# A change to a kernel

A Trainium2 kernel in raw Bass. Each change is traced through the code before it is run; then its result is given, and at the end why.

## The inputs

From the reference program:

~~~python
kernel_name = 'mk_lm_tower_d2_tok_ids256_r4_019969'
~~~

The reference program's inputs, by name, type and shape:

~~~text
x: int32 [64, 256]
L0_tok_emb_2: float32 [125000, 64]
L0_tok_emb_3: float32 [125000, 64]
L0_tok_emb_4: float32 [125000, 64]
L0_attn_kw1: float32 [64, 64]
L0_attn_kb1: float32 [64]
L0_attn_kw2: float32 [32, 64]
L0_attn_kb2: float32 [32]
L0_attn_qw1: float32 [64, 64]
L0_attn_qb1: float32 [64]
L0_attn_qw2: float32 [32, 64]
L0_attn_qb2: float32 [32]
L0_attn_vw: float32 [64, 64]
L0_attn_vb: float32 [64]
L0_ffn_W_gat: float32 [64, 16]
L0_ffn_att_src: float32 [4, 4]
L0_ffn_att_dst: float32 [4, 4]
L0_ffn_b_gat: float32 [16]
L0_ffn_ln_gamma: float32 [16]
L0_ffn_ln_beta: float32 [16]
L0_ffn_W1: float32 [4, 64, 128]
L0_ffn_b1: float32 [4, 128]
L0_ffn_W2: float32 [4, 128, 64]
L0_ffn_b2: float32 [4, 64]
L0_ffn_edge_index: int32 [2, 262144]
L1_attn_W_qkv: float32 [192, 64]
L1_attn_b_qkv: float32 [192]
L1_attn_kln_w: float32 [16, 1, 4]
L1_attn_kln_b: float32 [16, 1, 4]
L1_attn_vln_w: float32 [16, 1, 4]
L1_attn_vln_b: float32 [16, 1, 4]
L1_attn_W_proj: float32 [64, 64]
L1_attn_b_proj: float32 [64]
L1_ffn_attention_mask: float32 [8, 1, 1, 1024]
L1_ffn_wr: float32 [64, 1]
L1_ffn_br: float32 [1]
L1_ffn_w1: float32 [64, 256]
L1_ffn_b1: float32 [256]
L1_ffn_w2: float32 [256, 64]
L1_ffn_b2: float32 [64]
~~~

## The kernel

This version passes the check below. Parts that the changes do not touch are left out, as marked.

~~~python
from contextlib import ExitStack
import concourse.bass as bass
from concourse import mybir
ALU = mybir.AluOpType
ACT = mybir.ActivationFunctionType
AX = mybir.AxisListType
F32 = mybir.dt.float32
BF16 = mybir.dt.bfloat16
I32 = mybir.dt.int32
U32 = mybir.dt.uint32
P = 128
B, T, D = 64, 256, 64
M = B * T
TILES = M // P
# ... lines 15 to 17 left out
ST = 4
SB = ST // 2
SLOTS = TILES // ST
TURNS = SLOTS // 2
SN = ST * P
# ... lines 23 to 29 left out
EXPERTS, HEADS = 4, 4
HID = 2 * D
KEY_BASE = 1 << 29
ROW = 24
# ... lines 34 to 36 left out
KEEP = T // 2 - 1
# ... lines 38 to 43 left out
CONST, CONST_N = columns([
    ("ident", 128), ("causal", 384), ("fold", 1), ("sin_scale", 1),
    ("sin_bias", 1), ("eps", 1), ("iota", 128), ("bit_sign", 7), ("before", 128), ("embed", 512),
# ... lines 47 to 49 left out
WEIGHT, WEIGHT_N = columns([
    ("k_w1", 128), ("q_w1", 128), ("k_w2", 128), ("q_w2", 128), ("v_w", 128), ("k_b1", 1), ("q_b1", 1), ("k_b2", 1), ("q_b2", 1), ("v_b", 64),
# ... lines 52 to 57 left out
class Chain:
    def __init__(self, eng, sem):
        self.eng, self.sem, self.base, self.n = eng, sem, 0, 0
    def step(self, ins):
        ins.then_inc(self.sem, 1)
        self.n += 1
    def settle(self):
        self.eng.wait_ge(self.sem, self.base + self.n)
# ... lines 66 to 70 left out
    def end(self, turns):
        assert self.n == self.per_turn, (self.n, self.per_turn)
        self.base, self.n = 0, self.start + turns * self.per_turn
def pause(eng, sem, value, spent):
    eng.wait_ge(sem, value)
    eng.sem_inc(spent, 1)
# ... lines 77 to 87 left out
def exact_rows(do, v, to, row, part, rest, kept, C):
    for n in range(3):
        do(v.tensor_copy(to, row if n == 0 else rest))
        do(v.tensor_copy(part, to))
        do(v.tensor_tensor(rest, row if n == 0 else rest, part, ALU.subtract))
        if n == 0:
            do(v.tensor_scalar(kept, part, C("ident")[:, 0:1], None, ALU.mult))
        else:
            do(v.scalar_tensor_tensor(out=kept, in0=part, scalar=C("ident")[:, n:n + 1], in1=kept, op0=ALU.mult, op1=ALU.add))
# ... lines 97 to 111 left out
def ln_root(nc, mem, act, s_sums, s_root):
    act.wait_ge(s_sums, 1)
    nc.scalar.activation(mem["rstd"][:], mem["rstd"][:], ACT.Sqrt, scale=1.0 / D, bias=mem["C"]("eps")).then_inc(s_root, 1)
def ln_finish(nc, mem, dve, s_sums, s_root):
    dve.sem_inc(s_sums, 1)
    dve.wait_ge(s_root, 1)
    nc.vector.reciprocal(mem["rstd"][:], mem["rstd"][:])
def staggered(eng, step, stages, chain=None, per_turn=0):
    def edge(n):
        step([n - s if 0 <= n - s < SLOTS else None for s in range(stages)], n % 2)
    first = stages + (stages % 2)
    for n in range(first):
        edge(n)
    turns = (SLOTS - first) // 2
    with eng.Fori(0, turns) as i:
        if chain is not None:
            chain.turn(i, per_turn)
        for r in range(2):
            step([i * 2 + (first + r - s) for s in range(stages)], r)
        if chain is not None:
            chain.end(turns)
    for n in range(SLOTS, SLOTS + stages - 1):
# ... lines 134 to 141 left out
BLOCKS = 8
SIDES = TILES // BLOCKS
ROWS_T = CHUNKS * PC
ET = 2
EN = ET * P
ESLOTS = TILES // ET
pool_cols = lambda t: t.rearrange("p (n c) -> p n c", c=CH)[:, :, 0:GC]
# ... lines 149 to 156 stand in the diff
    with ExitStack() as ctx:
        sb = lambda name, shape, dt=F32: ctx.enter_context(nc.sbuf_tensor("fr_" + name, shape, dt))
        ps = lambda name, shape: ctx.enter_context(nc.psum_tensor("fr_" + name, shape, F32))
        sems = []
        def sem(name):
            sems.append(ctx.enter_context(nc.semaphore("fr_" + name)))
            return sems[-1]
        low = hash_space[0:B]
        triple = lambda ap: ap.rearrange("b (n t) -> b n t", n=3)
        hashes, quot, quotf = triple(low[:, 0:3 * T]), triple(low[:, 3 * T:6 * T].bitcast(I32)), triple(low[:, 6 * T:9 * T])
        idf, idi = low[:, 9 * T:10 * T + 3], low[:, 10 * T + 4:11 * T + 4].bitcast(I32)
        rows = sb("rows", [P, TILES, 3], I32)
        ring = sb("ring", [P, RINGS, 3, ST, D])
        ends = late[:, 0:2 * COLS].rearrange("p (two c) -> p two c", two=2)
# ... lines 171 to 175 left out
        x0, x1 = sb("x0", [P, 2, SB, D]), sb("x1", [P, ST, D])
        xt = sb("xt", [P, T])
        hid, u, phi = sb("hid", [P, 2, T]), sb("u", [P, 2, T]), sb("phi", [P, 2, T])
        val, sm = sb("val", [P, 2, SB, D]), sb("sm", [P, SB, 384])
        junk, spare = sb("junk", [P, 2, ST, D]), sb("spare", [P, 1])
        away, var, std = (sb(n, [P, 2, TILES]) for n in ("away", "var", "std"))
        wx, wide = sb("wx", [P, 2, ROW]), sb("wide", [P, 2, 16])
        tab = sb("tab", [P, TILES, ROW])
        rest = sb("rest", [P, BLOCKS, 4, 16])
        turned = ps("turned", [P, COLS])
        p_a, p_b, p_c, p_d = (ps("p" + n, [P, 512]) for n in "abcd")
        idx_t = p_a[:, 0:6 * B].rearrange("p (n b) -> p n b", b=B)
        p_emb, p_xt, p_x1, p_tab = p_a[:, 0:T], p_a[:, T:], p_a[:, 0:T], p_a[:, T:T + ST * ROW]
        p_hid, p_ph = (p[:].rearrange("p (kq t) -> p kq t", kq=2) for p in (p_b, p_c))
        p_sc = (p_b, p_c)
        p_v, p_o = p_d[:, 0:T], p_d[:, T:]
        out_p = p_o.rearrange("p (t d) -> p t d", d=D)
        s_const, s_ids, s_edges, s_weights = sem("const"), sem("ids"), sem("edges"), sem("weights")
        s_dve, s_act, s_hash, s_idx_t, s_rows, s_iota = sem("dve"), sem("act"), sem("hash"), sem("idxt"), sem("rows"), sem("iota")
        s_landed = [sem("landed%d" % r) for r in range(RINGS)]
        s_turn_go, s_turned = sem("turngo"), sem("turned")
        s_tops, s_tops_back, s_sorted = sem("tops"), sem("topsback"), sem("sorted")
        s_tops_w, s_low_w, s_keys, s_tab_w = sem("topsw"), sem("loww"), sem("keys"), sem("tabw")
        s_emb, s_ev, s_std0, s_std1, s_x0, s_x1, s_xt_p, s_xt, s_x1_p, s_x1t, s_wx = (
            sem(n) for n in ("emb", "ev", "std0", "std1", "x0", "x1", "xtp", "xt", "x1p", "x1t", "wx"))
        s_hid_p, s_hid, s_v, s_val, s_ph, s_u, s_fold, s_phi, s_sc, s_sm, s_out, s_res, s_tab_p, s_tab = (
            sem(n) for n in ("hidp", "hid", "v", "val", "ph", "u", "fold", "phi", "sc", "sm", "out", "res", "tabp", "tab"))
        ident = C("ident")
        kept = {"k": keys, "t": tops}
        slot = lambda s: slice(s * ST, s * ST + ST)
# ... lines 206 to 212 stand in the diff
        @block.sync
        def _(sp):
            sp.dma_start(idi, ids).then_inc(s_ids, 16)
            sp.dma_start(c[:], consts).then_inc(s_const, 16)
            sp.dma_start(ends, edges.rearrange("two (p c) -> p two c", p=P)).then_inc(s_edges, 16)
            sp.dma_start(w[:], weights).then_inc(s_weights, 16)
            def store(s):
                sp.wait_ge(s_tab, s + 1)
                sp.dma_start(table_dram.rearrange("(t p) r -> p t r", p=P)[:, slot(s)], tab[:, slot(s)]).then_inc(s_tab_w, 16)
# ... lines 222 to 233 left out
            for s in range(24, SLOTS):
                store(s)
            sp.wait_ge(s_tab_w, 16 * SLOTS)
            sp.wait_ge(s_keys, 16)
        @block.gpsimd
        def _(pool):
            nc.gpsimd.iota(nodes, pattern=[[-1, COLS]], base=EDGES - 1, channel_multiplier=-COLS).then_inc(s_iota, 1)
            pool.wait_ge(s_rows, 1)
            for s in range(SLOTS):
# ... lines 243 to 245 left out
                for n in range(3):
                    for t in range(ST):
                        pool.indirect_dma_start(
                            out=ring[:, r, n, t, :], out_offset=None, in_=tables[n],
                            in_offset=bass.IndirectOffsetOnAxis(ap=rows[:, s * ST + t, n:n + 1].bitcast(U32), axis=0),
                        ).then_inc(s_landed[r], 16)
        @block.scalar
        def _(act):
# ... lines 254 to 256 left out
            def one_set():
                ch.step(a.activation(spare[:], C("zero"), ACT.Silu)); ch.settle()
            def evict(s):
                act.wait_ge(s_emb, s + 1)
                for t in range(ST):
                    at = (t % 2) * P + (t // 2) * D
                    ins = a.activation(h[:, s * ST + t], p_emb[:, at:at + D], ACT.Copy, accum_out=away[:, 0, s * ST + t:s * ST + t + 1])
                    if t == ST - 1:
                        ins.then_inc(s_ev, 1)
                act.wait_ge(s_ev, s + 1)
            def squares(s, ln):
                ch.step(a.activation(away[:, ln, slot(s)], away[:, ln, slot(s)], ACT.Copy, scale=-1.0 / D)); ch.settle()
                for t in range(ST):
                    col = slice(s * ST + t, s * ST + t + 1)
                    ch.step(a.activation(junk[:, ln, t], h[:, s * ST + t], ACT.Square, bias=away[:, ln, col], accum_out=var[:, ln, col]))
                ch.settle()
            def root(s, ln):
# ... lines 274 to 288 stand in the diff
                if is_slot(s):
                    act.wait_ge(s_xt_p, s + 1)
                    a.activation(xt[:], p_xt, ACT.Copy).then_inc(s_xt, 1)
# ... lines 292 to 299 stand in the diff
                        ins = a.activation(h[:, before * ST + t], out_p[:, t], ACT.Copy, accum_out=away[:, 1, before * ST + t:before * ST + t + 1])
# ... lines 301 to 321 stand in the diff
            v = nc.vector
            ch.step(v.memset(idf[:, 0:3], 0.0))
            dve.wait_ge(s_ids, 16)
            ch.step(v.tensor_copy(idf[:, 3:], idi))
            ch.settle()
            for n in range(3):
                power = float(PRIME ** (n + 1) % VOCAB)
                earlier = idf[:, 3:] if n == 0 else hashes[:, n - 1, :]
                ch.step(v.scalar_tensor_tensor(out=hashes[:, n, :], in0=idf[:, 2 - n:2 - n + T], scalar=power, in1=earlier, op0=ALU.mult, op1=ALU.add))
# ... lines 331 to 339 left out
            v.tensor_copy(rows[:].rearrange("p (b two) n -> p n two b", two=2),
                          idx_t.rearrange("p (n two) b -> p n two b", two=2)).then_inc(s_rows, 1)
# ... lines 342 to 352 left out
            turns = [0]
            done = [0]
            at = [0]
            def score_weights():
                dve.wait_ge(s_weights, 16)
                gat = W("w_gat").rearrange("p (two f) -> p two f", two=2)
                ch.step(v.tensor_copy(wx[:, :, 0:16], gat))
                for n, name in enumerate(("att_src", "att_dst")):
                    ch.step(v.tensor_tensor(wide[:], gat, repeat(W(name), 2), ALU.mult)); ch.settle()
                    ch.step(v.tensor_reduce(wx[:, :, 16 + 4 * n:20 + 4 * n], wide[:].rearrange("p two (h e) -> p two h e", e=EXPERTS), AX.X, ALU.add)); ch.settle()
                dve.sem_inc(s_wx, 1)
            def normed(s, ln):
                dve.wait_ge((s_std0, s_std1)[ln], s + 1)
                ch.step(v.reciprocal(std[:, ln, slot(s)], std[:, ln, slot(s)])); ch.settle()
                for t in range(ST):
                    col = slice(s * ST + t, s * ST + t + 1)
                    to = x1[:, t] if ln else x0[:, t % 2, t // 2]
                    ins = v.tensor_scalar(to, h[:, s * ST + t], away[:, ln, col], std[:, ln, col], ALU.add, ALU.mult)
                ins.then_inc((s_x0, s_x1)[ln], 1)
            def split(j):
                tiles = slice(j * 32, j * 32 + 32)
                block_rows = tab[:, tiles, 0:16].rearrange("p (h k) f -> p k h f", k=BLOCKS)
                part = lambda n: parts[:, n, :, j * 64:j * 64 + 64].rearrange("p k (h f) -> p k h f", f=16)
                dve.wait_ge(s_tab, j * 8 + 8)
                ch.step(v.tensor_copy(part(0), block_rows)); ch.settle()
                ch.step(v.tensor_tensor(rest[:], block_rows, part(0), ALU.subtract)); ch.settle()
                ch.step(v.tensor_copy(part(1), rest[:])); ch.settle()
# ... lines 380 to 406 stand in the diff
            def exchange(arr, step, lo_from=None):
                pairs = lambda t: t.rearrange("p (n two d) -> p n two d", two=2, d=step)
                a = pairs(kept[arr][now[0]])
                left, right = a[:, :, 0, :], a[:, :, 1, :]
                o = pairs(kept[arr][1 - now[0]])
                if lo_from is not None:
                    left = pairs(lo_from)[:, :, 0, :]
                    ch.step(v.tensor_copy(right, pairs(lo_from)[:, :, 1, :]))
                    ch.settle()
                ch.step(v.tensor_tensor(o[:, :, 0, :], left, right, ALU.min))
                ch.step(v.tensor_tensor(o[:, :, 1, :], left, right, ALU.max))
                ch.settle()
                now[0] = 1 - now[0]
                if arr == "k":
                    done[0] += 1
                    between(done[0])
            def turn(arr):
                turns[0] += 1
                dve.sem_inc(s_turn_go, 1)
                if arr == "k":
                    between(done[0] + 0.8)
                dve.wait_ge(s_turned, turns[0])
                return turned[:, 0:COLS if arr == "k" else P]
# ... lines 430 to 452 left out
            for k in range(1, 19):
# ... lines 454 to 456 left out
                elif k <= 10:
# ... lines 458 to 460 left out
                elif k == 11:
                    negate(cur[:, 0:COLS // 2], C("bit_sign")[:, 0:1])
                    negate(cur[:, COLS // 2:], C("flip")[:, 0:1])
                elif k < 18:
# ... lines 465 to 478 left out
            dve.sem_inc(s_sorted, 1)
# ... lines 480 to 483 left out
            dve.sem_inc(s_sorted, 1)
            src, side, keep, starts, drop, hi, lo = (mem[n] for n in ("src", "side", "keep", "starts", "drop", "hi", "lo"))
            few = tmp[:, 0:ROWS_T].rearrange("p (n c) -> p n c", c=PC)
            def prepare(part):
                if part == 0:
# ... lines 489 to 495 left out
                if part == 1:
# ... lines 497 to 499 left out
                if part == 2:
                    ch.step(v.tensor_scalar(tmp, key, 14, 1, ALU.logical_shift_right, ALU.bitwise_and)); ch.settle()
                    ch.step(v.tensor_copy(keep, tmp)); ch.settle()
                    ch.step(v.tensor_scalar(starts, keep, -1.0, 1.0, ALU.mult, ALU.add)); ch.settle()
                    ch.step(v.tensor_scalar(drop, starts, -BIG, None, ALU.mult))
                    ch.step(v.tensor_reduce(mem["has_start"][:], starts, AX.X, ALU.max))
                    ch.step(v.tensor_copy(mem["first_keep"][:], keep[:, 0:1]))
                    ch.step(v.memset(mem["zeros"][:], 0.0))
            ready = 0
            while at[0] < STEPS * 3:
# ... lines 510 to 516 stand in the diff
                prepare(ready)
                ready += 1
            split(3)
            ch.settle()
        @block.tensor
        def _(pe):
            pe.wait_ge(s_const, 16)
            pe.wait_ge(s_hash, 1)
            for n in range(3):
                for half in range(2):
                    mm = pe.transpose(idx_t[:, n * 2 + half, :], hashes[:, n, half * P:half * P + P], ident[0:B, 0:B])
            mm.then_inc(s_idx_t, 1)
            turns = [0]
            def turn(arr, buffer):
                turns[0] += 1
                pe.wait_ge(s_turn_go, turns[0])
                for b in range((COLS if arr == "k" else P) // P):
                    mm = pe.transpose(turned[:, b * P:b * P + P], kept[arr][buffer][:, b * P:b * P + P], ident)
                mm.then_inc(s_turned, 1)
            def turn_at(stages):
                done, nth = 0, 0
                for n, (arr, top) in enumerate(PHASES[:-1]):
                    extra = 1 if n == 18 else 0
                    if top > 11:
                        for first in (0, top - 7):
                            if nth == turns[0] and done + first <= stages:
                                turn(arr, (done + first + extra) % 2)
                            nth += 1
                    done += top
                for n in range(2):
                    if nth + n == turns[0] and stages > STAGES_OF_SORT:
                        turn("t", n)
# ... lines 549 to 558 stand in the diff
                        mm = pe.matmul(p_emb[:, half * P:half * P + P], scale,
                                       ring[:, r, n].rearrange("p (b two) d -> p two b d", two=2)[:, half], start=(n == 0), stop=(n == 2))
                mm.then_inc(s_emb, 1)
# ... lines 562 to 586 stand in the diff
                        k, q = (phi[b * D:b * D + D, kq] for kq in range(2))
# ... lines 588 to 625 stand in the diff
    with ExitStack() as ctx:
        sb = lambda name, shape, dt: ctx.enter_context(nc.sbuf_tensor(name, shape, dt))
        sem = lambda name: ctx.enter_context(nc.semaphore("es_" + name))
        ps = lambda name, shape: ctx.enter_context(nc.psum_tensor(name, shape, F32))
        C, W, xts, parts = mem["C"], mem["W"], mem["xts"], mem["parts"]
        src, side, keep, starts, drop, hi, lo, within = (mem[n] for n in ("src", "side", "keep", "starts", "drop", "hi", "lo", "within"))
        away = sb("es_away", [P, 2, PC * P], F32)
        hot = sb("es_hot", [P, 2, 2, OH, P], BF16)
        pick = sb("es_pick", [P, 2, 2, BLOCKS, 4 * P], BF16)
        turned = pick[:, 0, 1].rearrange("p k n -> p (k n)").bitcast(F32)[:, 0:5 * P]
# ... lines 636 to 638 left out
        row0 = sb("es_row0", [P, ROW], F32)
        got = sb("es_got", [P, 2, CH, ROW], F32)
# ... lines 641 to 646 left out
        st = sb("es_st", [P, 2, CH + 1, ROW], F32)
        hid, y = sb("ex_hid", [P, 2, EN], F32), sb("ex_y", [P, ET, EXPERTS * D], F32)
        counts, iota = ps("es_counts", [P, 512])[:, 0:P], ps("es_iota", [P, 512])[:, 0:P]
        p_hid, p_y = ps("ex_phid", [P, 2, EN]), ps("ex_py", [P, ET, EXPERTS * D])
        p_got = ps("es_pgot", [P, PAIRS, 512])
        s_hid_p, s_hid, s_y_p, s_y, s_y_out = (sem(n) for n in ("hidp", "hid", "yp", "y", "yout"))
        s_dve, s_act, s_first, s_row0, s_diff, s_ex, s_state, s_spent, s_hot, s_used = (
            sem(n) for n in ("dve", "act", "first", "row0", "diff", "ex", "state", "spent", "hot", "used"))
        s_turned_p, s_turned, s_rows, s_pick, s_got_p, s_taken = (
            sem(n) for n in ("turnedp", "turned", "rows", "pick", "gotp", "taken"))
        s_landed, s_free, s_stored, s_away = ([sem(n + "0"), sem(n + "1")] for n in ("landed", "free", "stored", "away"))
# ... lines 658 to 660 left out
        def _(sp):
            states = state_dram.rearrange("(p c) r -> p c r", p=P)
            for r in range(2):
                sp.sem_inc(s_stored[r], 16)
            sp.sem_inc(s_y_out, 16)
            def load(n, r):
                sp.dma_start(away[:, r], rows[bass.ds(n, 1), :].broadcast_to([P, PC * P])).then_inc(s_away[r], 16)
            sp.wait_ge(s_turned, 2)
            by_block = sorted_keys[0:4 * P * P].rearrange("(b c p) -> c b p", b=4, p=P)
            sp.dma_start(by_block, turned[:, 0:4 * P].rearrange("c (b p) -> c b p", p=P)).then_inc(s_rows, 16)
            sp.dma_start(sorted_keys[4 * P * P:ROWS_T * P].rearrange("(c p) -> c p", p=P), turned[0:ROWS_T - 4 * P, 4 * P:5 * P]).then_inc(s_rows, 16)
# ... lines 672 to 705 left out
        def _(act):
# ... lines 707 to 710 left out
            a.activation(turned[:, 0:4 * P], p_turned[:, 0:4 * P], ACT.Copy).then_inc(s_turned, 1)
            a.activation(turned[0:last, 4 * P:5 * P], p_turned[0:last, 4 * P:5 * P], ACT.Copy).then_inc(s_turned, 1)
            def squares(r, half):
                for k in range(BLOCKS):
                    a.activation(pick[:, r, half, k], away[:, r, half * 4 * P:half * 4 * P + 4 * P], ACT.Square, bias=C("away")[:, k:k + 1]).then_inc(s_act, 1)
            def ones(nth, r, half):
                pause(act, s_act, nth * BLOCKS, s_spent)
                a.activation(pick[:, r, half], pick[:, r, half], ACT.Relu, scale=-1.0, bias=C("ones")).then_inc(s_pick, 1)
            act.wait_ge(s_rows, 32)
            for n in range(2):
                act.wait_ge(s_away[n], 16)
                for half in range(2):
                    squares(n, half)
                    ones(n * 2 + half + 1, n, half)
            def turn(i, with_experts, picks=2):
                for r in range(2):
                    c = i * 2 + r
                    if r < picks:
                        pause(act, s_away[r], i * 16 + 32, s_spent)
                        pause(act, s_got_p, c * PAIRS + 2, s_spent)
                        squares(r, 0)
                    if with_experts:
                        pause(act, s_hid_p, c * EXPERTS + 2, s_spent)
                        for n in range(2):
                            a.activation(hid[:, n], p_hid[:, n], ACT.Gelu, bias=W("e_b1")[:, n:n + 1]).then_inc(s_hid, 1)
# ... lines 736 to 739 left out
                    if with_experts:
                        pause(act, s_hid_p, c * EXPERTS + 4, s_spent)
                        for n in range(2):
                            pause(act, s_y_p, c * EXPERTS + n + 1, s_spent)
                            a.activation(hid[:, n], p_hid[:, n], ACT.Gelu, bias=W("e_b1")[:, n + 2:n + 3]).then_inc(s_hid, 1)
                    if r < picks:
                        pause(act, s_got_p, c * PAIRS + 4, s_spent)
                        squares(r, 1)
# ... lines 748 to 758 left out
        def _(pe):
            pe.wait_ge(s_first, 1)
            pe.matmul(counts, hot[:, 0, 0, 0, :], hot[:, 0, 1, 0, :], start=True, stop=False, skip_group_check=True).then_inc(s_used, 2)
            for b in range(5):
                n = min(P, ROWS_T - b * P)
                mm = pe.transpose(p_got[:].rearrange("p q n -> p (q n)")[0:n, b * P:b * P + P], within[:, b * P:b * P + n], C("ident"))
            mm.then_inc(s_turned_p, 1)
            def pair(n, r, q, first=False):
# ... lines 767 to 770 left out
                for c in range(2):
                    at = (q % 2) * 2 + c
                    for k in range(BLOCKS):
                        for part in range(3):
# ... lines 775 to 777 left out
            def expert(c, n):
# ... lines 779 to 781 left out
                mm.then_inc(s_hid_p, 1)
# ... lines 783 to 792 left out
            pe.wait_ge(s_turned, 2)
            pe.sem_inc(s_y, 1)
# ... lines 795 to 829 left out
            pe.matmul(counts, hot[:, 0, 0, 0, :], mem["zeros"][:], start=False, stop=True, skip_group_check=True).then_inc(s_used, 1)
        @block.vector
        def _(dve):
# ... lines 833 to 837 left out
            dve.sem_inc(s_first, 1)
# ... lines 839 to 845 left out
            def take(n, r, q):
                pause(dve, s_got_p, n * PAIRS + q + 1, s_spent)
                ch.step(v.tensor_tensor(prod[:], p_got[:, q].rearrange("p (c h f) -> p c h f", c=2, f=16), spread(own[:, 2 * q:2 * q + 2, :], 16), ALU.mult)); ch.settle()
                dve.sem_inc(s_taken, 1)
# ... lines 850 to 866 left out
            def turn(i, takes=2):
                for r in range(2):
# ... lines 869 to 900 left out
                    dve.sem_inc(s_free[r], 1)
# ... lines 902 to 904 left out
                    dve.sem_inc(s_state, 1)
# ... lines 906 to 922 left out
            ch.step(v.tensor_copy(mem["last"][:], st[:, 1, CH, :]))
# ... lines 924 to 926 left out
def join_runs(nc, mem, state_dram, end_dram):
    C = mem["C"]
    with ExitStack() as ctx:
        sb = lambda name, shape, dt: ctx.enter_context(nc.sbuf_tensor("jr_" + name, shape, dt))
        ps = lambda name, shape: ctx.enter_context(nc.psum_tensor("jr_" + name, shape, F32))
        sem = lambda name: ctx.enter_context(nc.semaphore("jr_" + name))
# ... lines 933 to 945 left out
        s_dve, s_total, s_pre, s_end, s_end_t, s_endd, s_pos, s_posok, s_row, s_wide, s_tr, s_ex, s_exd, s_car, s_back, s_ex2, s_ex2d, s_new, s_scat = (
            sem(n) for n in ("dve", "total", "pre", "end", "endt", "endd", "pos", "posok", "row", "wide", "tr", "ex", "exd", "car", "back", "ex2", "ex2d", "new", "scat"))
        block = ctx.enter_context(nc.Block())
        @block.vector
        def _(dve):
# ... lines 951 to 967 left out
            dve.sem_inc(s_wide, 1)
# ... lines 969 to 984 left out
            dve.sem_inc(s_car, 1)
# ... lines 986 to 1000 left out
            dve.sem_inc(s_ex2, 1)
# ... lines 1002 to 1008 left out
            dve.sem_inc(s_new, 1)
        @block.tensor
        def _(pe):
            pe.wait_ge(s_total, 1)
            pe.matmul(p_pre[:], C("before"), total[:], start=True, stop=True).then_inc(s_pre, 1)
            pe.wait_ge(s_end, 1)
            pe.transpose(p_end[:], end_f[:], C("ident")).then_inc(s_end_t, 1)
# ... lines 1016 to 1043 left out
def gate(nc, mem, state_dram, y_dram):
    h, xc, mean, rstd, C, W = mem["h"], mem["xc"], mem["mean"], mem["rstd"], mem["C"], mem["W"]
# ... lines 1046 to 1048 left out
    with ExitStack() as ctx:
        sb = lambda name, shape, dt=F32: ctx.enter_context(nc.sbuf_tensor("gt_" + name, shape, dt))
        sem = lambda name: ctx.enter_context(nc.semaphore("gt_" + name))
# ... lines 1052 to 1063 left out
        s_pool, s_spent, s_dve, s_var, s_std, s_t, s_exp, s_gates, s_last, s_xc, s_sq, s_used, s_sums, s_root = (
            sem(n) for n in ("pool", "spent", "dve", "var", "std", "t", "exp", "gates", "last", "xc", "sq", "used", "sums", "root"))
        s_landed, s_free, s_y = ([sem(n + "0"), sem(n + "1")] for n in ("landed", "free", "y"))
# ... lines 1067 to 1069 left out
        def _(sp):
            sp.sem_inc(s_used, 2)
# ... lines 1072 to 1077 left out
        def _(pool):
            for r in range(2):
                pool.sem_inc(s_free[r], 1)
# ... lines 1081 to 1089 left out
        def _(act):
            with act.Fori(0, TURNS) as i:
                for r in range(2):
                    pause(act, s_var, i * 2 + r + 1, s_spent)
                    nc.scalar.activation(sd[:], sd[:], ACT.Sqrt, scale=1.0 / 16, bias=C("eps")).then_inc(s_std, 1)
# ... lines 1095 to 1103 left out
            nc.scalar.activation(rstd[:], rstd[:], ACT.Sqrt, scale=1.0 / D, bias=C("eps")).then_inc(s_root, 1)
        @block.vector
        def _(dve):
# ... lines 1107 to 1112 left out
            with dve.Fori(0, TURNS) as i:
                ch.turn(i, 2 * GATE_STEPS)
                for r in range(2):
# ... lines 1116 to 1120 left out
                    dve.sem_inc(s_free[r], 1)
# ... lines 1122 to 1152 left out
                    dve.sem_inc(s_gates, 1)
# ... lines 1154 to 1159 left out
                    dve.sem_inc(s_spent, 1)
# ... lines 1161 to 1167 left out
def graph_experts(nc, mem, ids, tables, edges, consts, weights, sorted_keys, table_dram, state_dram, end_dram, y_dram):
    with ExitStack() as ctx:
# ... lines 1170 to 1173 left out
        with nc.sbuf_tensor("late", [P, 4 * COLS], I32) as late, nc.sbuf_tensor("hash_space", [P, 3 * TILES * 16 // 2], F32) as hash_space:
# ... lines 1175 to 1187 left out
def head_attention(nc, mem):
    h, xc, rstd, C, W = mem["h"], mem["xc"], mem["rstd"], mem["C"], mem["W"]
    NG = SB * 2 * H1
    with ExitStack() as ctx:
        sb = lambda name, shape: ctx.enter_context(nc.sbuf_tensor("a1_" + name, shape, F32))
        ps = lambda name, shape: ctx.enter_context(nc.psum_tensor("a1_" + name, shape, F32))
        sem = lambda name: ctx.enter_context(nc.semaphore("a1_" + name))
        x, xt, qt, rt = sb("x", [P, 2, 2, SB, D]), sb("xt", [P, 2, T]), sb("qt", [P, 2, T]), sb("rt", [P, 2, T])
# ... lines 1196 to 1198 left out
        bias = ctx.enter_context(nc.sbuf_tensor("a1_bias", [P, SB * 2 * D + D], BF16))
        ones = ctx.enter_context(nc.sbuf_tensor("a1_ones", [P, P], BF16))
        part, rest, kept = (sb(n, [P, SB * 2 * D + D]) for n in ("part", "rest", "kept"))
        gj, sq_h = sb("gj", [P, 2, 2, SB, D]), sb("sqh", [P, ST, D])
        p_xt, p_q, p_kvm, p_o, p_prj = (ps("p" + n, [P, 512]) for n in ("xt", "q", "kvm", "o", "prj"))
        p_kv = [ps("pkv%d" % r, [P, 512]) for r in range(2)]
        s_bias, s_x, s_hx, s_xt_p, s_xt, s_q_p, s_q, s_kv_p, s_sq, s_var, s_std, s_norm, s_kv, s_kvm_p, s_kvm, s_o, s_rt, s_p, s_gj, s_dve, s_pool, s_sums, s_root, s_spent = (
            sem(n) for n in ("bias", "x", "hx", "xtp", "xt", "qp", "q", "kvp", "sq", "var", "std", "norm", "kv", "kvmp", "kvm", "o", "rt", "p", "gj", "dve", "pool", "sums", "root", "spent"))
# ... lines 1207 to 1213 left out
        def _(dve):
# ... lines 1215 to 1219 left out
            def step(slots, r):
# ... lines 1221 to 1229 left out
                if last is not None:
                    ln_centre(do, lambda: dve.sem_inc(s_spent, 1), v, mem, at(last))
# ... lines 1232 to 1237 left out
                if last is not None:
                    ln_squares(do, lambda: dve.sem_inc(s_spent, 1), v, mem, at(last), sq_h[:])
                if products is not None:
                    pause(dve, s_o, products + 1, s_spent)
                    v.tensor_tensor(rt[:, r], p_o[:, 0:T], xt[:, r], ALU.add).then_inc(s_rt, 1)
# ... lines 1243 to 1255 left out
            dve.sem_inc(s_bias, 1)
# ... lines 1257 to 1259 left out
        def _(pool):
            def step(slots, r):
# ... lines 1262 to 1266 left out
                if qkv is not None:
                    pause(pool, s_norm, qkv + 1, s_spent)
                    nc.gpsimd.tensor_tensor(halves(o), halves(o), repeat(W("kv_ln_w"), 2), ALU.mult).then_inc(s_pool, 1)
                    pause(pool, s_pool, qkv + 1, s_spent)
                    nc.gpsimd.tensor_tensor(halves(o), halves(o), repeat(W("kv_ln_b"), 2), ALU.add).then_inc(s_kv, 1)
            staggered(pool, step, STAGES)
        @block.tensor
        def _(pe):
            def step(slots, r):
# ... lines 1276 to 1284 left out
                if qkv is not None:
                    pe.matmul(p_q[:, 0:T], W("q_w"), xt[:, o], start=True, stop=True).then_inc(s_q_p, 1)
                if products is not None:
# ... lines 1288 to 1292 left out
                    pe.matmul(p_o[:, 0:T], kvm[:], qt[:, r], start=True, stop=True).then_inc(s_o, 1)
# ... lines 1294 to 1313 left out
        def _(act):
            a = nc.scalar
            def step(slots, r):
                new, qkv, products, _ = slots
                o = 1 - r
                if qkv is not None:
# ... lines 1320 to 1322 left out
                    a.activation(qt[:, o], p_q[:, 0:T], ACT.Identity, bias=W("q_b")).then_inc(s_q, 1)
                    pause(act, s_var, qkv + 1, s_spent)
                    a.activation(sd[:], sd[:], ACT.Sqrt, scale=1.0 / (C1 - 1)).then_inc(s_std, 1)
                if new is not None:
# ... lines 1327 to 1329 left out
                    a.activation(xt[:, r], p_xt[:, 0:T], ACT.Copy).then_inc(s_xt, 1)
                if products is not None:
                    pause(act, s_p, products + 1, s_spent)
                    a.activation(gj[:, r].rearrange("p two b d -> p (two b d)"), p_prj[:, 0:ST * D], ACT.Gelu).then_inc(s_gj, 1)
            staggered(act, step, STAGES)
            ln_root(nc, mem, act, s_sums, s_root)
def route(nc, mem):
    xc, rstd, C, W = mem["xc"], mem["rstd"], mem["C"], mem["W"]
    Q = TILES // 4
    ROUNDS = (KEEP + 7) // 8
    with ExitStack() as ctx:
        sb = lambda name, shape: ctx.enter_context(nc.sbuf_tensor("rt_" + name, shape, F32))
        ps = lambda name, shape: ctx.enter_context(nc.psum_tensor("rt_" + name, shape, F32))
        sem = lambda name: ctx.enter_context(nc.semaphore("rt_" + name))
# ... lines 1344 to 1347 left out
        s_dve, s_w, s_w_p, s_kept, s_kept_p = (sem(n) for n in ("dve", "w", "wp", "kept", "keptp"))
        block = ctx.enter_context(nc.Block())
        @block.vector
        def _(dve):
# ... lines 1352 to 1361 left out
            v.tensor_scalar(rw[:], rw[:], W("route_b"), None, ALU.add).then_inc(s_w, 1)
# ... lines 1363 to 1391 left out
def depth_mlp(nc, mem):
    h, xc, rstd, C, W = mem["h"], mem["xc"], mem["rstd"], mem["C"], mem["W"]
    with ExitStack() as ctx:
        sb = lambda name, shape: ctx.enter_context(nc.sbuf_tensor("m_" + name, shape, F32))
        ps = lambda name, shape: ctx.enter_context(nc.psum_tensor("m_" + name, shape, F32))
        sem = lambda name: ctx.enter_context(nc.semaphore("m_" + name))
        mem["kept"] = sb("kept", [P, TILES])
        route(nc, mem)
        x, xt, hid = sb("x", [P, 2, 2, SB, D]), sb("xt", [P, 2, T]), sb("hid", [P, 2, 2, SN])
        y = sb("y", [P, ST, D])
        kept = mem["kept"]
        p_xt, p_hid, p_y = ps("pxt", [P, 512]), [ps("phid%d" % m, [P, SB, 512]) for m in range(2)], [ps("py%d" % r, [P, 512]) for r in range(2)]
        y_p = lambda r: p_y[r][:, 0:ST * D].rearrange("p (t d) -> p t d", d=D)
        s_x, s_hx, s_xt_p, s_xt, s_hid_p, s_hid, s_y_p, s_dve, s_taken, s_spent = (
            sem(n) for n in ("x", "hx", "xtp", "xt", "hidp", "hid", "yp", "dve", "taken", "spent"))
# ... lines 1407 to 1411 left out
        def _(dve):
# ... lines 1413 to 1417 left out
            def step(slots, r):
                new, _, before, last = slots
# ... lines 1420 to 1425 left out
                if last is not None:
                    pause(dve, s_y_p, last + 1, s_spent)
                    do(v.tensor_tensor(y[:], y_p(o), repeat(W("m_b2"), ST), ALU.add))
                    dve.sem_inc(s_taken, 1)
# ... lines 1430 to 1441 left out
        def _(pe):
            def step(slots, r):
# ... lines 1444 to 1449 left out
                if hidden is not None:
                    for m in range(2):
                        for b in range(SB):
                            mm = pe.matmul(p_hid[m][:, b, 0:T], W("m_w1")[b * D:b * D + D, m * P:m * P + P], xt[b * D:b * D + D, o], start=True, stop=True)
                        mm.then_inc(s_hid_p, 1)
# ... lines 1455 to 1468 left out
        def _(act):
            def step(slots, r):
                new, hidden = slots[:2]
                o = 1 - r
                if hidden is not None:
                    for m in range(2):
                        pause(act, s_hid_p, hidden * 2 + m + 1, s_spent)
                        nc.scalar.activation(hid[:, o, m].rearrange("p (b t) -> p b t", b=SB), p_hid[m][:, :, 0:T], ACT.Gelu_apprx_tanh, bias=W("m_b1")[:, m:m + 1]).then_inc(s_hid, 1)
                if new is not None:
                    pause(act, s_xt_p, new + 1, s_spent)
                    nc.scalar.activation(xt[:, r], p_xt[:, 0:T], ACT.Copy).then_inc(s_xt, 1)
            staggered(act, step, STAGES)
def lm_tower_kernel(nc, ids, emb_2, emb_3, emb_4, edges, consts, weights, scratch, out):
    sorted_keys, table_dram, state_dram, top_dram, wt_dram, end_dram, y_dram = scratch
    with ExitStack() as ctx:
# ... lines 1484 to 1494 left out
        with nc.semaphore("s_out") as s_out, nc.Block() as block:
            @block.sync
            def _(sp):
                sp.dma_start(out.rearrange("b (two p) d -> p b two d", p=P), h[:].rearrange("p (b two) d -> p b two d", two=2)).then_inc(s_out, 16)
# ... lines 1499 to 1533 left out
        both = np.zeros((2 * m.shape[0], 2 * m.shape[1]), m.dtype)
# ... lines 1535 to 1575 left out
~~~

## The check

Each version is built for the chip and then run in the instruction-level simulator with its race detector on. The run must end, and the outputs must be finite and agree with the reference within bounds. A version can fail by a data race, a semaphore race, a deadlock, NaN or inf, wrong values, a read of memory that it has not written, or a refusal by the build. The simulator fills memory that was never written with NaN and refuses most reads of bytes that still belong to an earlier tile.

## Change 1, to the kernel above

~~~diff
--- before.py
+++ after.py
@@ -149,8 +149,9 @@
 pe_cols = lambda t: t.rearrange("p (n c) -> p n c", c=CH)[:, :, GC:]
 RINGS = 5
 STAGES_OF_SORT = 189
+PARTS_AT = (0.0, 1.75, 4.6)
 def step_time(s):
-    return 7 + 6.4 * s if s < 9 else 64.6 + 5.56 * (s - 9)
+    return 11 + 6.3 * s if s < 9 else 67.7 + 5.5 * (s - 9)
 def front(nc, mem, ids, tables, edges, consts, weights, sorted_keys, table_dram):
     c, w, h, C, W = mem["c"], mem["w"], mem["h"], mem["C"], mem["W"]
     hash_space, late, parts, xts = mem["hash_space"], mem["late"], mem["parts"], mem["xts"]
@@ -206,7 +207,7 @@
         PHASES = [("k", top) for top in range(1, 19)] + [("k", 18), ("t", 14)]
         final, final_top = (sum(range(1, 19)) + 1 + 18) % 2, 14 % 2
         is_slot = lambda s: 0 <= s < SLOTS
-        STEPS = SLOTS + 2
+        STEPS = SLOTS + 3
         top_dram = mem["top_dram"]
         stage = ExitStack()
         block = stage.enter_context(nc.Block())
@@ -274,15 +275,11 @@
                 a.activation(std[:, ln, slot(s)], var[:, ln, slot(s)], ACT.Sqrt, scale=1.0 / D, bias=C("eps")).then_inc((s_std0, s_std1)[ln], 1)
             evict(0)
             squares(0, 0)
+            root(0, 0)
+            one_set()
             act.wait_ge(s_weights, 16)
             for s in range(STEPS):
-                before, last = s - 1, s - 2
-                if is_slot(s):
-                    root(s, 0)
-                if is_slot(last):
-                    root(last, 1)
-                if s < STEPS - 1:
-                    one_set()
+                before, last = s - 1, s - 3
                 if is_slot(before):
                     act.wait_ge(s_fold, before + 1)
                     a.activation(phi[:], u[:], ACT.Sin, scale=C("sin_scale"), bias=C("sin_bias")).then_inc(s_phi, 1)
@@ -292,8 +289,26 @@
                 if is_slot(last):
                     act.wait_ge(s_x1_p, last + 1)
                     a.activation(xts[:, last * 2:last * 2 + 2], p_x1.rearrange("p (t n) -> p t n", t=2), ACT.Copy).then_inc(s_x1t, 1)
+                if is_slot(s):
+                    act.wait_ge(s_hid_p, s * 2 + 2)
+                    for kq in range(2):
+                        a.activation(hid[:, kq], p_hid[:, kq], ACT.Tanh, bias=W("q_b1" if kq else "k_b1")).then_inc(s_hid, 1)
+                if is_slot(s + 1):
+                    evict(s + 1)
+                    squares(s + 1, 0)
+                if is_slot(last):
                     act.wait_ge(s_tab_p, last + 1)
                     a.activation(tab[:, slot(last)], p_tab.rearrange("p (t r) -> p t r", r=ROW), ACT.Copy).then_inc(s_tab, 1)
+                if is_slot(s):
+                    act.wait_ge(s_ph, s * 2 + 2)
+                    for kq in range(2):
+                        a.activation(u[:, kq], p_ph[:, kq], ACT.Tanh, bias=W("q_b2" if kq else "k_b2")).then_inc(s_u, 1)
+                if is_slot(s + 1):
+                    root(s + 1, 0)
+                if is_slot(s - 2):
+                    root(s - 2, 1)
+                if is_slot(s):
+                    one_set()
                 if is_slot(before):
                     act.wait_ge(s_out, before + 1)
                     for t in range(ST):
@@ -301,21 +316,10 @@
                         if t == ST - 1:
                             ins.then_inc(s_res, 1)
                     act.wait_ge(s_res, before + 1)
+                    squares(before, 1)
                 if is_slot(s):
-                    act.wait_ge(s_hid_p, s * 2 + 2)
-                    for kq in range(2):
-                        a.activation(hid[:, kq], p_hid[:, kq], ACT.Tanh, bias=W("q_b1" if kq else "k_b1")).then_inc(s_hid, 1)
                     act.wait_ge(s_v, s + 1)
                     a.activation(val[:].rearrange("p two b d -> p (two b d)"), p_v, ACT.Copy).then_inc(s_val, 1)
-                    act.wait_ge(s_ph, s * 2 + 2)
-                    for kq in range(2):
-                        a.activation(u[:, kq], p_ph[:, kq], ACT.Tanh, bias=W("q_b2" if kq else "k_b2")).then_inc(s_u, 1)
-                if is_slot(s + 1):
-                    evict(s + 1)
-                if is_slot(before):
-                    squares(before, 1)
-                if is_slot(s + 1):
-                    squares(s + 1, 0)
         @block.vector
         def _(dve):
             ch = Chain(dve, s_dve)
@@ -380,27 +384,27 @@
                 ch.step(v.tensor_tensor(rest[:], rest[:], part(1), ALU.subtract)); ch.settle()
                 ch.step(v.tensor_copy(part(2), rest[:])); ch.settle()
             def attention(s, part):
-                if part == 0 and is_slot(s - 1):
-                    dve.wait_ge(s_u, (s - 1) * 2 + 2)
-                    v.scalar_tensor_tensor(out=u[:], in0=u[:], scalar=C("fold"), in1=u[:], op0=ALU.mult, op1=ALU.max).then_inc(s_fold, 1)
-                if part == 2 and s == 0:
-                    score_weights()
-                if part == 1:
+                if part == 0:
                     if is_slot(s):
                         normed(s, 0)
-                    if is_slot(s - 2):
-                        normed(s - 2, 1)
-                if part == 2:
+                    if is_slot(s - 3):
+                        normed(s - 3, 1)
+                if part == 1:
                     if is_slot(s - 1):
                         for b in range(SB):
                             dve.wait_ge(s_sc, (s - 1) * SB + b + 1)
                             v.tensor_tensor(sm[:, b], p_sc[b][:, 0:384], C("causal"), ALU.mult).then_inc(s_sm, 1)
+                    if s == 0:
+                        score_weights()
                     if s % 8 == 3 and s > 8:
                         split(s // 8 - 1)
+                if part == 2 and is_slot(s):
+                    dve.wait_ge(s_u, s * 2 + 2)
+                    v.scalar_tensor_tensor(out=u[:], in0=u[:], scalar=C("fold"), in1=u[:], op0=ALU.mult, op1=ALU.max).then_inc(s_fold, 1)
             def between(stages):
                 while at[0] < STEPS * 3:
                     s, part = divmod(at[0], 3)
-                    if step_time(s) + part * 1.6 > stages:
+                    if step_time(s) + PARTS_AT[part] > stages:
                         break
                     attention(s, part)
                     at[0] += 1
@@ -510,7 +514,7 @@
                 s, part = divmod(at[0], 3)
                 attention(s, part)
                 at[0] += 1
-                if s >= SLOTS - 1 and ready < 3 and (part == 2 or s >= SLOTS):
+                if s >= SLOTS - 1 and ready < 3 and part != 1:
                     prepare(ready)
                     ready += 1
             while ready < 3:
@@ -549,10 +553,8 @@
             def embed(s):
                 r = s % RINGS
                 pe.wait_ge(s_landed[r], (s // RINGS + 1) * (3 * ST * 16))
-                if s >= 1:
-                    pe.wait_ge(s_xt, s)
-                if s >= 3:
-                    pe.wait_ge(s_tab, s - 2)
+                if s >= 4:
+                    pe.wait_ge(s_x1t, s - 3)
                 for half in range(2):
                     for n in range(3):
                         scale = C("embed")[:, (3 if half else n) * P:(4 if half else n + 1) * P]
@@ -562,25 +564,18 @@
             embed(0)
             pe.wait_ge(s_weights, 16)
             for s in range(STEPS):
-                before, last = s - 1, s - 2
+                before, last = s - 1, s - 3
                 t = step_time(s)
-                turn_at(t + 1.75)
+                turn_at(t + 0.1)
                 if is_slot(s):
                     pe.wait_ge(s_x0, s + 1)
                     pe.wait_ge(s_ev, s + 1)
+                    if s >= 4:
+                        pe.wait_ge(s_tab, s - 3)
                     for half in range(2):
                         mm = pe.transpose(p_xt[:, half * P:half * P + P], x0[:, half].rearrange("p b d -> p (b d)"), ident)
                     mm.then_inc(s_xt_p, 1)
-                if is_slot(last):
-                    pe.wait_ge(s_x1, last + 1)
-                    if is_slot(s):
-                        pe.wait_ge(s_xt, s + 1)
-                    else:
-                        pe.wait_ge(s_tab, last)
-                    for two in range(2):
-                        mm = pe.transpose(p_x1[:, two * P:two * P + P], x1[:, 2 * two:2 * two + 2].rearrange("p two d -> p (two d)"), ident)
-                    mm.then_inc(s_x1_p, 1)
-                turn_at(t + 2.3)
+                turn_at(t + 0.9)
                 if is_slot(before):
                     pe.wait_ge(s_phi, before + 1)
                     for b in range(SB):
@@ -588,38 +583,54 @@
                         pe.matmul(p_sc[b][:, 0:256], k[:, 0:P], q, start=True, stop=True)
                         pe.matmul(p_sc[b][:, 256:384], k[:, P:T], q[:, P:T], start=True, stop=True).then_inc(s_sc, 1)
                 if is_slot(last):
+                    pe.wait_ge(s_x1, last + 1)
+                    for two in range(2):
+                        mm = pe.transpose(p_x1[:, two * P:two * P + P], x1[:, 2 * two:2 * two + 2].rearrange("p two d -> p (two d)"), ident)
+                    mm.then_inc(s_x1_p, 1)
+                if is_slot(before):
+                    if before >= 1:
+                        pe.wait_ge(s_res, before)
+                    pe.wait_ge(s_val, before + 1)
+                    pe.matmul(p_o, ident, h[:, slot(before)].rearrange("p t d -> p (t d)"), start=True, stop=False, skip_group_check=True)
+                turn_at(t + 2.2)
+                if is_slot(s):
+                    pe.wait_ge(s_xt, s + 1)
+                    if is_slot(before):
+                        pe.wait_ge(s_sm, before * SB + 2)
+                    for kq in range(2):
+                        pe.matmul(p_hid[:, kq], W("q_w1" if kq else "k_w1"), xt[:], start=True, stop=True).then_inc(s_hid_p, 1)
+                turn_at(t + 2.9)
+                if is_slot(s + 1):
+                    embed(s + 1)
+                if is_slot(last):
                     pe.wait_ge(s_x1t, last + 1)
                     pe.wait_ge(s_wx, 1)
+                    if is_slot(s):
+                        pe.wait_ge(s_xt, s + 1)
+                    elif last >= 1:
+                        pe.wait_ge(s_tab, last)
                     for two in range(2):
                         mm = pe.matmul(p_tab[:, two * 2 * ROW:two * 2 * ROW + 2 * ROW], xts[:, last * 2 + two], wx[:].rearrange("p two r -> p (two r)"), start=True, stop=True)
                     mm.then_inc(s_tab_p, 1)
-                turn_at(t + 3.25)
+                turn_at(t + 3.6)
+                if is_slot(s):
+                    for kq in range(2):
+                        pe.wait_ge(s_hid, s * 2 + kq + 1)
+                        pe.matmul(p_ph[:, kq], W("q_w2" if kq else "k_w2"), hid[:, kq], start=True, stop=True).then_inc(s_ph, 1)
+                turn_at(t + 4.2)
                 if is_slot(before):
-                    pe.wait_ge(s_val, before + 1)
-                    pe.matmul(p_o, ident, h[:, slot(before)].rearrange("p t d -> p (t d)"), start=True, stop=False, skip_group_check=True)
                     for b in range(SB):
                         pe.wait_ge(s_sm, before * SB + b + 1)
                         pe.matmul(out_p[:, 2 * b, :], sm[:, b, 0:P], val[:, 0, b, :], start=False, stop=True, skip_group_check=True)
                         pe.matmul(out_p[:, 2 * b + 1, :], sm[:, b, P:2 * P], val[:, 0, b, :], start=False, stop=False, skip_group_check=True)
                         mm = pe.matmul(out_p[:, 2 * b + 1, :], sm[:, b, 2 * P:3 * P], val[:, 1, b, :], start=False, stop=True, skip_group_check=True)
                     mm.then_inc(s_out, 1)
-                turn_at(t + 3.6)
+                turn_at(t + 5.0)
                 if is_slot(s):
-                    pe.wait_ge(s_xt, s + 1)
-                    for kq in range(2):
-                        pe.matmul(p_hid[:, kq], W("q_w1" if kq else "k_w1"), xt[:], start=True, stop=True).then_inc(s_hid_p, 1)
-                    if is_slot(before):
-                        pe.wait_ge(s_res, before + 1)
                     pe.matmul(p_v, C("ones_row")[0:1], repeat(W("v_b")[0:1], ST), start=True, stop=False, skip_group_check=True)
                     for half in range(2):
                         mm = pe.matmul(p_v[:, half * P:half * P + P], xt[:, half * P:half * P + P], W("v_w"), start=False, stop=(half == 1), skip_group_check=True)
                     mm.then_inc(s_v, 1)
-                    for kq in range(2):
-                        pe.wait_ge(s_hid, s * 2 + kq + 1)
-                        pe.matmul(p_ph[:, kq], W("q_w2" if kq else "k_w2"), hid[:, kq], start=True, stop=True).then_inc(s_ph, 1)
-                turn_at(t + 5.0)
-                if is_slot(s + 1):
-                    embed(s + 1)
         stage.close()
         clear(nc, sems)
 def edge_stream(nc, mem, sorted_keys, table_dram, state_dram, y_dram):
~~~

### Trace

1. Hunks, in order.
- `PARTS_AT`, `step_time`: new interleave times against the sort stages.
- `STEPS = SLOTS + 3`: 35 trips, SLOTS = 32.
- ACT prologue: `root(0, 0)`, `one_set()` hoisted; `last = s - 3`.
- ACT loop: new order phi(s-1), xt(s), xts(s-3), hid(s), evict/squares(s+1), tab(s-3), u(s), root(s+1,0), root(s-2,1), then out copy and squares(s-1,1).
- ACT tail: only val(s) stays at the end.
- DVE `attention`: part 0 normed(s,0), normed(s-3,1); part 1 sm(s-1), `score_weights`, `split`; part 2 fold(s).
- `prepare` condition becomes `part != 1`.
- `embed`: waits on `s_xt`, `s_tab` removed; `s_x1t >= s - 3` added.
- PE loop: p_xt(s) gains `s_tab >= s - 3`; p_x1 moves after the scores and loses its waits on `s_xt`/`s_tab`.
- PE rest: opening `p_o` matmul moves early with `s_res >= before`; p_hid gains `s_sm`; order embed, p_tab, p_ph, out accumulation, p_v; p_v loses `s_res >= before + 1`.

2. Banks. Each `p_a..p_d` is [128, 512] fp32, one 2 KiB bank. `p_a` holds p_emb and p_x1 (columns 0:256), p_xt (256:512), p_tab (256:352). `p_b` holds p_hid and p_sc[0]; `p_c` holds p_ph and p_sc[1]; `p_d` holds p_v (0:256) and p_o (256:512). The Trainium skill, "PSUM — Partial Sum Buffer", states that two engines on one bank × quadrant at once collide even at disjoint columns, and that guards must go by bank, not address. All these operands span 128 partitions.

3. Bank `p_a`, trip s = 10 on PE. First write: p_xt(10), after `s_x0 >= 11`, `s_ev >= 11`, `s_tab >= 7`. Earlier ACT readers: evict(10) (closed by `s_ev`), tab(6) (closed by `s_tab >= 7`), xts(6) (closed by `s_x1t >= 7` in trip 9), xt(9) (closed by `s_xt >= 10` in trip 9). That write is safe. ACT then runs `act.wait_ge(s_xt_p, s + 1)` and copies `p_xt` (256:512) to `xt`.

4. The next PE write to `p_a` is the p_x1 transpose pair for last = 7, columns 0:256. Between p_xt(10) and it, PE waits on `s_phi >= 10` and `s_x1 >= 8`, plus possibly `s_turn_go` in `turn_at(t + 0.9)`. The old code had `pe.wait_ge(s_xt, s + 1)` here; it is gone, and the same wait now stands later, before p_hid. Does any remaining wait imply that xt(10) has finished? `s_phi >= 10` comes from phi(9), which ACT issues before xt(10), so it says nothing about xt(10). `s_x1 >= 8` comes from DVE normed(7,1) in part 0 of trip 10, which waited only on `s_std1 >= 8`, raised by root(7,1) in ACT trip 9. `s_turn_go` at stages ≤ t + 0.9 comes from DVE before part 1 (t + 1.75); DVE first depends on xt(10) at fold(10) in part 2. Nothing orders ACT's read of `p_xt` against PE's write of `p_x1` in the same bank.

5. Is the overlap real in time? ACT runs phi(9), a 512-element Sin, then at once the 256-element xt(10) copy, provided p_xt(10) is done, which PE issued before waiting on `s_phi`. PE, released by that same phi, issues four score matmuls and then the two transposes into `p_a`. Both streams start from one event, so overlap is plausible, and unordered in any case. First occurrence: s = 3 (last = 0, `is_slot(3)`); it repeats through s = 31. Finding: a PSUM bank conflict on `p_a`. The bytes are disjoint, so the data itself is not corrupted by address.

6. Remaining `p_a` writes. embed(11) waits `s_x1t >= 8` (xts(7) read) and follows `s_xt >= 11` before p_hid; closed. For s+1 < 4 no p_x1 exists, and `s_xt` still precedes. p_tab(7) follows embed(11) and waits `s_x1t >= 8`, `s_wx`, `s_xt >= 11`. ACT meanwhile runs evict(11), which waits `s_emb >= 12` and hid(10) only, reading `p_emb`. PE has no `s_ev` wait before p_tab(7). That is a second unordered pair on `p_a`: ACT read 0:256, PE write 256:352. In the old order p_tab(last) came after `s_ev >= s + 1` with the next embed at the end of the trip.

7. Bank `p_d`, ordering. Trip 10: opening p_o(9) waits `s_res >= 9` (out copy 8) and `s_val >= 10` (val(9) read of p_v); closed. p_v(10) comes directly after the out accumulation that raises `s_out` to 10, with `s_res >= before + 1` removed. ACT, released by `s_out >= 10`, reads `out_p` (256:512) in four copies while PE writes p_v (0:256). Only `turn_at(t + 5.0)` lies between; a `s_turn_go` there can follow fold(10), but the out copy comes after u(10) on ACT, so it is not covered. Third bank conflict, first at s = 1, earlier than step 5's.

8. Written-bits in `p_d`. p_o start=True clears the bank's bits, sets 256:512; the accumulation follows with no other start in that bank; p_v start=True comes afterwards and clears bits, not data. p_v(9) was read before p_o(9) opened. Values hold.

9. Banks `p_b`, `p_c`. Scores(9) wait `s_phi >= 10`; phi(9) follows fold(9), u(9), which needed hid(9), so p_hid and p_ph readers are done. p_hid(10) waits `s_sm >= 20`, both masks of slot 9; p_ph(10) follows it. Closed by that wait.

10. SBUF. x0(10) written in DVE trip 10 after fold(9), which depends on p_xt(9). x1(7): normed waits `s_std1 >= 8` from root(7,1) in ACT trip 9, after xts(6), which follows p_x1(6); closed. xt(11) waits on p_xt(11), issued after p_v(10), whose completion precedes it in matmul order. val(10) waits `s_v`, after the accumulation reading val(9). u(10) waits `s_ph`, downstream of scores(9) and `s_phi`. root(s-2,1) reads var from squares in trip s-1, settled. `h` slot 9: p_o reads it, ACT overwrites after `s_out`.

11. Deadlock. DVE part 0 needs root(s,0) and root(s-3,1), both in ACT trip s-1 after u(s-1); part 1 needs scores(s-1), reachable after p_xt(s) and phi; part 2 needs p_ph(s), after p_tab, which needs `s_wx` (trip 0 part 1) and xts. `split(0)` at s = 11 waits `s_tab >= 8`, tab(7) in trip 10. `turn_at` offsets 0.1, 0.9, 2.2–4.2, 5.0 put turns issued before parts at 1.75 and 4.6 against PE work: a turn at stage ≤ t + 0.9 precedes scores, ≤ t + 4.2 follows p_ph or precedes it. A DVE turn between t + 0.9 and 1.75 is served at t + 2.2, after scores, needing nothing from part 1; one between 3.6 and 4.6 is served after p_ph. No cycle found. Last trip s = 34: last = 31, `s_tab >= 31` is met by trip 33. The sort lines and the ring waits are left out.

12. Weighing. No deadlock and no wrong value follows from the printed lines. Three unordered cross-engine pairs share a bank: p_v against the out copy on `p_d` from s = 1, p_x1 against xt and p_tab against evict on `p_a` from s = 3. The old code carried explicit waits (`s_res >= before + 1`, `s_xt >= s + 1`) for two of them. A pass is possible only if disjoint columns go unflagged. The forecast is a data race by PSUM bank conflict, first on `p_d`.

Verdict before the run: it fails with a data race (chance of passing: 30 in 100).

### Result

The version failed with a data race.

~~~text
PsumBankConflict: PSUM bank conflict (core 0): Activation READ(fr_pd) and the earlier PE WRITE(fr_pd) both use PSUM bank 7, partitions 0-31, and nothing orders them: the earlier instruction is PE instruction #51 and engine Activation is only synchronized with PE instructions through #50.
Prior Instruction I-4366 :  PE Matmult out=[dt.float32@fr_pd_set:[[512, 128], [1, 256]]] in=[dt.float32@weights_set+644:[[4220, 1], [0, 4], [1, 64]], dt.float32@consts_set+1557:[[1693, 1], [1, 128]]] start_tensor_calc=True stop_tensor_calc=False tile_size=(32, 128) tile_position=(0, 0) 
Current Instruction I-1388 : ACT Activation wait:S[fr_out]>=1 out=[dt.float32@h_set:[[8192, 128], [1, 64]], dt.float32@fr_away_set+128:[[256, 128], [1, 1]]] in=[dt.float32@fr_pd_set+256:[[512, 128], [1, 64]], 0, 1, 0] func=ActivationFunctionType.Copy 
~~~

## Trying a fix

Step 7 found it: PE #51 is trip 1's `ones_row` write to `p_v`; Activation, released by `s_out >= 1` and synchronized through #50, reads `fr_pd` at +256, bank 7. Restore `s_res` before `p_v`; steps 4 and 6 likewise need `s_xt` before `p_x1`, `s_ev` before `p_tab`.

~~~diff
--- before.py
+++ after.py
@@ -585,4 +585,6 @@
                 if is_slot(last):
                     pe.wait_ge(s_x1, last + 1)
+                    if is_slot(s):
+                        pe.wait_ge(s_xt, s + 1)
                     for two in range(2):
                         mm = pe.transpose(p_x1[:, two * P:two * P + P], x1[:, 2 * two:2 * two + 2].rearrange("p two d -> p (two d)"), ident)
@@ -606,4 +608,6 @@
                     pe.wait_ge(s_x1t, last + 1)
                     pe.wait_ge(s_wx, 1)
+                    if is_slot(s + 1):
+                        pe.wait_ge(s_ev, s + 2)
                     if is_slot(s):
                         pe.wait_ge(s_xt, s + 1)
@@ -628,4 +632,6 @@
                 turn_at(t + 5.0)
                 if is_slot(s):
+                    if is_slot(before):
+                        pe.wait_ge(s_res, before + 1)
                     pe.matmul(p_v, C("ones_row")[0:1], repeat(W("v_b")[0:1], ST), start=True, stop=False, skip_group_check=True)
                     for half in range(2):
~~~

Each wait puts the ACT read before the next PE write in its bank. The awaited copies need only PE work already issued and DVE parts already due, so no new cycle appears: `s_res` follows `s_out`, `s_xt` follows phi, `s_ev` follows hid and embed. After slot 31, `s_phi` and then `s_x1` close `p_x1` against the preceding tab copies. A fault hidden in left-out sort lines remains the chief risk. Chance of passing: 85 in 100.

The patched version passed the check.

The pass bears out the `p_d` cause: `pe.wait_ge(s_res, before + 1)` supplies the missing order, so the patch cures the reported race (the patched version was not run on a chip). The `s_xt` and `s_ev` hunks rest on the code, since no run tested either alone. Given up are, among others, the overlaps of `p_v` with the out copy, of `p_x1` with the `xt` copy and of `p_tab` with the evict copies; the rule allows none of these three. The later wait `s_res >= before` now only repeats an order already held.

## Why change 1 failed

The rule is from the Trainium skill, "PSUM — Partial Sum Buffer": two engines must not use one bank × quadrant at once, even at disjoint columns. That page reports a collision error and wrong read data on trn2, so a run on a chip is at risk too whenever the two accesses overlap in time (not run).

Before the change, `pe.wait_ge(s_res, before + 1)` held the `p_v` write back until ACT had copied `out_p`.

The trace in hindsight. Step 7 decided it, and step 12 ranked it first. The result settles step 12's doubt: disjoint columns of one bank are flagged.

The two `p_a` conflicts of steps 4 to 6 were not reached by the failing run. The patched version orders both, with `s_xt` before the `p_x1` transposes and `s_ev` before `p_tab`, so its pass does not show whether either would have been flagged.

Step 11's finding of no deadlock rested in part on left-out sort and ring lines; the patched version ran to its end with its added waits.

To carry over. When a change reorders PE work or drops waits where several views share one PSUM bank, list the views per bank and quadrant. For each PE write, find the wait, direct or through a chain, that orders it against every ACT or DVE access to the same bank and quadrant, above all for the matmul issued right after the increment that releases a reader.
